# A change to a kernel

A Trainium2 kernel in raw Bass. Each change is traced through the code before it is run; then its result is given, and at the end why.

## The inputs

From the reference program:

~~~python
kernel_name = 'mk_seq_postln_d1_jaxref_r8_ae1b4d'
_drawn_inputs = setup_inputs
def setup_inputs(seed: int=0):
    np.random.seed(seed)
    _w = jnp.asarray
    def _L0_attn_setup():
        import jax, jax.numpy as jnp
        import numpy as np
        D_MODEL = 256
        H = 16
        D_K = D_MODEL // H
        key = jax.random.key(seed)
        ks = jax.random.split(key, 9)
        b, n, d = (2, 256, D_MODEL)
        s = 1.0 / np.sqrt(d)
        return {'x': jax.random.normal(ks[0], (b, n, d), jnp.float32), 'Wq': jax.random.normal(ks[1], (d, d), jnp.float32) * s, 'bq': jax.random.normal(ks[2], (d,), jnp.float32) * 0.01, 'Wk': jax.random.normal(ks[3], (d, d), jnp.float32) * s, 'bk': jax.random.normal(ks[4], (d,), jnp.float32) * 0.01, 'Wv': jax.random.normal(ks[5], (d, d), jnp.float32) * s, 'bv': jax.random.normal(ks[6], (d,), jnp.float32) * 0.01, 'Wo': jax.random.normal(ks[7], (d, d), jnp.float32) * s, 'bo': jax.random.normal(ks[8], (d,), jnp.float32) * 0.01}
    _L0_attn_in = _L0_attn_setup()
    def _L0_ffn_setup():
        import jax, jax.numpy as jnp
        import numpy as np
        B, S, H = (1, 128, 256)
        F = 128
        E = 16
        K = 2
        NS = 1
        ROUTE_SCALE = 1.0
        key = jax.random.key(seed)
        ks = jax.random.split(key, 8)
        def w(k, shape, fan_in):
            return jax.random.normal(k, shape, jnp.float32) * fan_in ** (-0.5)
        return {'hidden_states': jax.random.normal(ks[0], (B, S, H), jnp.float32), 'gate_w': w(ks[1], (H, E), H), 'expert_bias': jnp.zeros((E,), jnp.float32), 'shared_gate_w': w(ks[2], (H, F * NS), H), 'shared_up_w': w(ks[3], (H, F * NS), H), 'shared_down_w': w(ks[4], (F * NS, H), F * NS), 'experts_gate_up': w(ks[5], (E, H, 2 * F), H), 'experts_down': w(ks[6], (E, F, H), F)}
    _L0_ffn_in = _L0_ffn_setup()
    _d = {'L0_attn_x': _L0_attn_in['x'], 'L0_attn_Wq': _L0_attn_in['Wq'], 'L0_attn_bq': _L0_attn_in['bq'], 'L0_attn_Wk': _L0_attn_in['Wk'], 'L0_attn_bk': _L0_attn_in['bk'], 'L0_attn_Wv': _L0_attn_in['Wv'], 'L0_attn_bv': _L0_attn_in['bv'], 'L0_attn_Wo': _L0_attn_in['Wo'], 'L0_attn_bo': _L0_attn_in['bo'], 'L0_ffn_gate_w': _L0_ffn_in['gate_w'], 'L0_ffn_expert_bias': _L0_ffn_in['expert_bias'], 'L0_ffn_shared_gate_w': _L0_ffn_in['shared_gate_w'], 'L0_ffn_shared_up_w': _L0_ffn_in['shared_up_w'], 'L0_ffn_shared_down_w': _L0_ffn_in['shared_down_w'], 'L0_ffn_experts_gate_up': _L0_ffn_in['experts_gate_up'], 'L0_ffn_experts_down': _L0_ffn_in['experts_down']}
    _x0 = _d['L0_attn_x']
    _d['L0_attn_x'] = jax.random.normal(jax.random.fold_in(jax.random.key(seed), 1), (4, 1024, 256), dtype=_x0.dtype)
    del _x0
    return _d
def setup_inputs(seed=0):
    import zlib
    import numpy as np
    out = dict(_drawn_inputs(seed))
    spreads = {'L0_ffn_expert_bias': (0.0, 0.1)}
    factors = {'L0_attn_bq': 8.0, 'L0_attn_bk': 8.0}
    for name, (base, spread) in spreads.items():
        noise = np.random.default_rng([zlib.crc32(name.encode()), seed]).standard_normal(out[name].shape)
        drawn = base * np.exp(spread * noise) if base else spread * noise
        out[name] = jnp.asarray(drawn.astype(out[name].dtype))
    for name, factor in factors.items():
        out[name] = (out[name] * factor).astype(out[name].dtype)
    return out
~~~

## The kernel

This version passes the check below. Parts that the changes do not touch are left out, as marked.

~~~python
from contextlib import ExitStack
import numpy as np
import concourse.bass as bass
from concourse import mybir
F32 = mybir.dt.float32
BF16 = mybir.dt.bfloat16
I32 = mybir.dt.int32
U32 = mybir.dt.uint32
ALU = mybir.AluOpType
ACT = mybir.ActivationFunctionType
AX = mybir.AxisListType
CONSTANTS = 6
P = 128
B, N, D = 4, 1024, 256
H, DK = 16, 16
DC = D // P
GH = 4
GROUPS = H // GH
GW = GH * DK
STEPS = B * GROUPS
CH = 512
HALVES = N // CH
CT = CH // P
NT = N // P
TILES = B * NT
E, F, TOPK = 16, 128, 2
EPS = 1e-5
NEG = -1e30
PRODUCTS = [(0, 0), (0, 1), (1, 0), (0, 2), (2, 0), (1, 1)]
KS = len(PRODUCTS) * DK
KM = KS + 3
# ... lines 32 to 35 left out
MAXES = []
for qt in range(NT):
    for half in range(qt // CT + 1):
        w = min(CH, (qt + 1) * P - half * CH)
        heads = 4 if w == P else 2 if w == 2 * P else 1
        MAXES += [(qt, h, heads, half, w) for h in range(0, GH, heads)]
NM = len(MAXES)
# ... lines 43 to 45 left out
def unit_width(u):
    qc, kt = UNITS[u]
    return CH - max(0, P * (kt - CT * qc))
def attention_order():
    main = [("scores", 0, 0), ("scores", 0, 1), ("weigh", -1, 0)]
    for u in range(NU - 1):
        main += [("scores", u + 1, 0), ("scores", u + 1, 1), ("weigh", u, 0)]
# ... lines 53 to 55 left out
    for item, c in zip(main, cost):
        order.append(item)
        if item == ("scores", 1, 1):
# ... lines 59 to 64 left out
        while n < NM and (spent + pieces[n] / 2) / sum(pieces) <= done / sum(cost):
# ... lines 66 to 70 left out
    assert n == NM
# ... lines 72 to 89 left out
        return None, 0
    at += len(RING_USERS)
    while not present(RING_USERS[at], second, False):
        at -= len(RING)
    return RING_USERS[at], 1
EARLY = [("max", n) for n in range(NM)]
EARLY.insert(NM0 + TURN_AFTER, ("turn_max", 0))
EARLY_BANKS = [6, 7]
EARLY_CHUNKS = 3
def early_share(c, g):
    slot = (c - (2 * B - EARLY_CHUNKS)) * 6 + g
    if slot < 0:
        return []
    per = len(EARLY) / (6 * EARLY_CHUNKS)
    return list(range(round(slot * per), round((slot + 1) * per)))
SECTIONS = 2
CHUNKS = B * HALVES
SEC_CHUNKS = CHUNKS // SECTIONS
SEC_TILES = TILES // SECTIONS
SEC_BLOCKS = SEC_TILES * TOPK + E
SEC_PAIRS = SEC_BLOCKS // 2
SEC_ROWS = SEC_BLOCKS * P
PAIRS = SECTIONS * SEC_PAIRS
FILLS = 4
ZEROS = 1024
ZSLOTS = 5
def wait_count(eng, sem, value):
    if isinstance(value, int) and value <= 0:
        return
    eng.wait_ge(sem, value)
def wait_apart(eng, sem, value, waited):
    eng.wait_ge(sem, value)
    eng.sem_inc(waited, 1)
def staggered(eng, stages, count, base=0, turns=None, until=None, beside=None):
    lag = max(b for b, _ in stages)
    def turn(t, k2, r):
        for behind, stage in stages:
            if isinstance(t, int) and not base <= t - behind < base + count:
                continue
            stage(t - behind, k2 + (r - behind) // 2, (r - behind) % 2)
    low, high = turns or (base, base + count + lag)
    start = max(base + lag + 2, low)
    start += start % 2
    end = min(base + count, high, until or high) // 2 * 2
    if start >= end:
        start = end = high
    for t in range(low, start):
        turn(t, t // 2, t % 2)
    if start < end:
        with eng.Fori(start // 2, end // 2) as j:
            turn(2 * j, j, 0)
            turn(2 * j + 1, j, 1)
    for t in range(end, high):
        turn(t, t // 2, t % 2)
        if beside is not None:
            beside(t)
def build(nc, x, xT, Wq, bq, Wk, bk, Wv, bv, Wo, bo, gate_w, expert_bias, sg_w, su_w, sd_w, gu_w, down_w, out):
    with ExitStack() as ctx:
        def sb(name, shape, dt):
            return ctx.enter_context(nc.sbuf_tensor(name, shape, dt))
        def sem(name):
            return ctx.enter_context(nc.semaphore(name))
        def dram(name, shape, dt):
            return nc.dram_tensor(name, shape, dt, kind="Internal").ap()
        qk_parts = dram("qk_parts", (2, 3, B * D, N), BF16)
        y_sorted = [dram(f"y_sorted{g}", (SEC_ROWS, D), F32) for g in range(SECTIONS)]
        z_sorted = [dram(f"z_sorted{g}", (SEC_ROWS, D), F32) for g in range(SECTIONS)]
        ps = ctx.enter_context(nc.psum_tensor("ps", [P, 8, CH], F32))
        wqk = sb("wqk", [P, 2, DC, D], F32)
        wv = sb("wv", [P, DC, D], F32)
        wo = sb("wo", [P, DC, D], F32)
        bqk = sb("bqk", [P, 2, DC], F32)
        bv_all = sb("bv_all", [P, D], F32)
        bo_all = sb("bo_all", [P, D], F32)
        gate = sb("gate", [P, DC, E], F32)
        ebias = sb("ebias", [P, E], F32)
        wsg = sb("wsg", [P, DC, F], F32)
        wsu = sb("wsu", [P, DC, F], F32)
        wsd = sb("wsd", [P, D], F32)
        wgu = sb("wgu", [P, E, DC, 2 * F], F32)
# ... lines 170 to 176 stand in the diff
        iota_blk = sb("iota_blk", [P, SEC_BLOCKS], F32)
        minus_half = sb("minus_half", [P, CT], F32)
        v_all = sb("v_all", [P, STEPS, NT, GW], F32)
        y_all = v_all[:, :, :, :].rearrange("p a b c -> p (a b c)").rearrange("p (t d) -> p t d", d=D)
        a_all = sb("a_all", [P, STEPS, NT, GW], F32)
        sh_all = a_all[:, :, :, :].rearrange("p a b c -> p (a b c)").rearrange("p (t d) -> p t d", d=D)
        stacks = sb("stacks", [P, 2, 2, GH, N], BF16)
        yT_all = stacks[:, :, :, :, :].rearrange("p a b c d -> p (a b c d)").bitcast(F32) \
            .rearrange("p (c t) -> p c t", c=DC)
        work = sb("work", [P, 8192], F32)
        def piece(at, *dims):
            n = int(np.prod(dims))
            v = work[:, at:at + n]
            if len(dims) == 2:
                v = v.rearrange("p (a b) -> p a b", b=dims[1])
            if len(dims) == 3:
                v = v.rearrange("p (a b c) -> p a b c", b=dims[1], c=dims[2])
            return v
        wqk_loaded = [sem("wq_loaded"), sem("wk_loaded")]
        bqk_loaded = sem("bqk_loaded")
        wv_loaded = sem("wv_loaded")
        bv_loaded = sem("bv_loaded")
        const_ready = sem("const_ready")
        const_zeroed = sem("const_zeroed")
        dve_waited = sem("dve_waited")
        pool_waited = sem("pool_waited")
        third = wgu[:, :, :, :].rearrange("p e c n -> p (e c n)")[:, 0:2 * GH * N // 2].bitcast(BF16) \
            .rearrange("p (s h t) -> p s h t", s=2, h=GH)
        qs = [stacks[:, 0, 0], stacks[:, 1, 0], third[:, 0]]
        ks = [stacks[:, 0, 1], stacks[:, 1, 1], third[:, 1]]
        ones_ready = sem("ones_ready")
        vg_ready = sem("vg_ready")
        stack_loaded = [sem(f"stack_loaded{r}") for r in range(STACKS)]
        def load_stacks(sp, i, r):
            for n, (qp, kp) in enumerate(PRODUCTS):
                for s, (dst, part) in enumerate(((qs, qp), (ks, kp))):
                    sp.dma_start(dst[r][n * DK:(n + 1) * DK],
                                 qk_parts[s, part, bass.ds(i * GW, GW), :]
                                 .rearrange("(h d) t -> d h t", d=DK)).then_inc(stack_loaded[r], 16)
        held = ctx.enter_context(ExitStack())
        vg = [held.enter_context(nc.sbuf_tensor(f"vg{r}", [P, NT, GH, 32], F32)) for r in range(2)]
        vg.append(work[:, 6144:7168].rearrange("p (t h e) -> p t h e", t=NT, h=GH))
        oT = [held.enter_context(nc.sbuf_tensor(f"oT{r}", [P, CH], F32)) for r in range(2)]
        mT = [held.enter_context(nc.sbuf_tensor(f"mT{r}", [3 * GH, CH], BF16)) for r in range(2)]
        recip = held.enter_context(nc.sbuf_tensor("recip", [P, CT, GH], F32))
        m_neg = held.enter_context(nc.sbuf_tensor("m_neg", [P, NT, GH], F32))
        m_neg_late = held.enter_context(nc.sbuf_tensor("m_neg_late", [P, CT, GH], F32))
        m_rest = held.enter_context(nc.sbuf_tensor("m_rest", [P, NT, GH], F32))
        m_parts = held.enter_context(nc.sbuf_tensor("m_parts", [P, NT, 3, GH], BF16))
        m_loaded = [sem(f"m_loaded{r}") for r in range(2)]
        score_max_ready = sem("score_max_ready")
        reduced = sem("reduced")
        m_step = sem("m_step")
        m_ready = [sem(f"m_ready{r}") for r in range(2)]
        mT_ready = [sem(f"mT_ready{r}") for r in range(2)]
        mT_copied = [sem(f"mT_copied{r}") for r in range(2)]
        def values(pool, i, r):
            pool.tensor_copy(vg[r][:, :, :, 0:DK],
                             v_all[:, bass.ds(i, 1)].rearrange("p a t (h e) -> p (a t) h e", e=DK))\
                .then_inc(vg_ready, 1)
        def piece_scores(pe, i, r, n, bank):
# ... lines 238 to 248 stand in the diff
            dst = ps[0:3 * GH, bank, :].bitcast(BF16)
            for t in range(CT):
                mm = pe.transpose(dst[:, t * P:(t + 1) * P],
                                  m_parts[:, qc * CT + t].rearrange("p r h -> p (r h)"), ident_b[:, :])
            mm.then_inc(mT_ready[qc], 1)
# ... lines 254 to 262 stand in the diff
            dve.tensor_copy(mT[qc][:, :], ps[0:3 * GH, bank, :].bitcast(BF16)[:, 0:CH]).then_inc(mT_copied[qc], 1)
        def max_parts(dve, i, qc):
            tiles = slice(qc * CT, (qc + 1) * CT)
            done = 7 * i + 3 * qc
            dve.wait_ge(reduced, NM * i + (NM if qc else NM0))
            if qc:
                dve.tensor_tensor(m_neg[:, tiles, :], m_neg[:, tiles, :], m_neg_late[:, :, :], ALU.min)\
                    .then_inc(m_step, 1)
                done += 1
                dve.wait_ge(m_step, done)
            wait_count(dve, mT_ready[qc], i)
            dve.tensor_copy(m_parts[:, tiles, 0, :], m_neg[:, tiles, :]).then_inc(m_step, 1)
            dve.wait_ge(m_step, done + 1)
            dve.tensor_tensor(m_rest[:, tiles, :], m_neg[:, tiles, :], m_parts[:, tiles, 0, :],
                              ALU.subtract).then_inc(m_step, 1)
            dve.wait_ge(m_step, done + 2)
            dve.tensor_copy(m_parts[:, tiles, 1, :], m_rest[:, tiles, :]).then_inc(m_step, 1)
            dve.wait_ge(m_step, done + 3)
            dve.tensor_tensor(m_parts[:, tiles, 2, :], m_rest[:, tiles, :], m_parts[:, tiles, 1, :],
                              ALU.subtract).then_inc(m_ready[qc], 1)
        def load_max(sp, i, r, qc):
            sp.wait_ge(mT_copied[qc], i + 1)
            for part in range(3):
                sp.dma_start(qs[r][KS + part:KS + part + 1, :, qc * CH:(qc + 1) * CH],
                             mT[qc][part * GH:(part + 1) * GH, :]).then_inc(m_loaded[qc], 16)
        with ExitStack() as c1:
            xt = [piece(1024 * i, DC, CH) for i in range(2)]
            rest = [piece(2048 + 512 * t, CH) for t in range(4)]
            parts = [piece(4096 + 768 * t, 768).bitcast(BF16).rearrange("p (r t) -> p r t", r=3) for t in range(4)]
            xt_loaded = [sem(f"xt_loaded{i}") for i in range(2)]
            proj_ready = [sem(f"proj_ready{t}") for t in range(4)]
            hi_ready = sem("hi_ready")
            rest_ready = [sem(f"rest_ready{t}") for t in range(4)]
            mid_ready = sem("mid_ready")
            lo_ready = sem("lo_ready")
            stored = [sem(f"stored{t}") for t in range(4)]
            v_ready = [sem(f"v_ready{i}") for i in range(2)]
            v_copied = [sem(f"v_copied{i}") for i in range(2)]
            big_loaded = sem("big_loaded")
            xT_v = xT.rearrange("(c p) t -> p c t", p=P)
            blk = c1.enter_context(nc.Block())
            @blk.sync
            def _(sp):
                def load(c, b, half):
                    wait_count(sp, v_ready[1], c - 1)
                    sp.dma_start(xt[half], xT_v[:, :, bass.ds(c * CH, CH)]).then_inc(xt_loaded[half], 16)
                def store(c, b, half):
                    for t in range(4):
                        sp.wait_ge(lo_ready, c * 4 + t + 1)
                        sp.dma_start(
                            qk_parts[t // 2, :, bass.ds(b * D + (t % 2) * P, P), half * CH:(half + 1) * CH]
                            .rearrange("r p t -> p r t"), parts[t]).then_inc(stored[t], 16)
                staggered(sp, [(0, load), (1, store)], CHUNKS, turns=(0, 4))
                for t in range(4):
                    sp.wait_ge(stored[t], 16 * HALVES)
                load_stacks(sp, 0, 0)
                staggered(sp, [(0, load), (1, store)], CHUNKS, turns=(4, 8))
                load_stacks(sp, 1, 1)
                load_max(sp, 0, 0, 0)
                store(CHUNKS - 1, B - 1, 1)
                for t in range(4):
                    sp.wait_ge(stored[t], 16 * CHUNKS)
            @blk.gpsimd
# ... lines 326 to 332 stand in the diff
                pool.wait_ge(const_zeroed, 6)
                pool.affine_select(out=ident[:, :], in_=ident[:, :], compare_op=ALU.not_equal, fill=1.0, base=0,
# ... lines 335 to 341 stand in the diff
                for r in range(2):
                    pool.memset(vg[r][:, :, :, DK:32], 1.0).then_inc(ones_ready, 1)
                pool.iota(iota_e[:, :], [[1, E]], base=0, channel_multiplier=0,
                          allow_small_or_imprecise_dtypes=True).then_inc(const_ready, 1)
                pool.iota(iota_blk[:, :], [[1, SEC_BLOCKS]], base=0, channel_multiplier=0,
                          allow_small_or_imprecise_dtypes=True).then_inc(const_ready, 1)
                def low(c, b, half):
                    for t in range(4):
                        pool.wait_ge(mid_ready, c * 4 + t + 1)
                        pool.tensor_tensor(parts[t][:, 2, :], rest[t], parts[t][:, 1, :],
                                           ALU.subtract).then_inc(lo_ready, 1)
                staggered(pool, [(0, low)], CHUNKS)
                for i in range(2):
                    pool.wait_ge(v_copied[i], HALVES)
                values(pool, 0, 0)
            @blk.scalar
            def _(act):
                for i, (w, bias) in enumerate(((Wq, bq), (Wk, bk))):
                    act.dma_start(wqk[:, i], w.rearrange("(c p) n -> p c n", p=P)).then_inc(wqk_loaded[i], 16)
                    act.dma_start(bqk[:, i], bias).then_inc(bqk_loaded, 16)
                act.dma_start(wv[:, :, :], Wv.rearrange("(c p) n -> p c n", p=P)).then_inc(wv_loaded, 16)
                act.dma_start(bv_all[:, :], bv.partition_broadcast(P)).then_inc(bv_loaded, 16)
                act.dma_start(bo_all[:, :], bo.partition_broadcast(P)).then_inc(big_loaded, 16)
                act.dma_start(ebias[:, :], expert_bias.partition_broadcast(P)).then_inc(big_loaded, 16)
                act.dma_start(wo[:, :, :], Wo.rearrange("(c p) n -> p c n", p=P)).then_inc(big_loaded, 16)
                act.dma_start(gate[:, :, :], gate_w.rearrange("(c p) n -> p c n", p=P)).then_inc(big_loaded, 16)
                act.dma_start(wsg[:, :, :], sg_w.rearrange("(c p) n -> p c n", p=P)).then_inc(big_loaded, 16)
                act.dma_start(wsu[:, :, :], su_w.rearrange("(c p) n -> p c n", p=P)).then_inc(big_loaded, 16)
                act.dma_start(wsd[:, :], sd_w).then_inc(big_loaded, 16)
                act.dma_start(wdn[:, :, :], down_w.rearrange("e p n -> p e n")).then_inc(big_loaded, 16)
                act.wait_ge(bqk_loaded, 32)
                def high(c, t):
                    act.wait_ge(proj_ready[t], c + 1)
                    wait_count(act, stored[t], 16 * c)
                    act.activation(parts[t][:, 0, :], ps[:, t, :], ACT.Identity,
                                   bias=bqk[:, t // 2, t % 2:t % 2 + 1]).then_inc(hi_ready, 1)
                def middle(c, t):
                    act.wait_ge(rest_ready[t], c + 1)
                    act.activation(parts[t][:, 1, :], rest[t], ACT.Copy).then_inc(mid_ready, 1)
                def split(c, b, half):
                    high(c, 0)
                    for t in range(1, 4):
                        high(c, t)
                        middle(c, t - 1)
                    middle(c, 3)
                staggered(act, [(0, split)], CHUNKS)
                act.wait_ge(big_loaded, 16 * 8)
            @blk.vector
            def _(dve):
                for r in range(STACKS):
                    dve.memset(ks[r][KS:KM], 1.0).then_inc(ones_ready, 1)
                dve.wait_ge(bqk_loaded, 32)
                dve.wait_ge(bv_loaded, 16)
                def early(c, g):
                    for k in early_share(c, g):
                        what, n = EARLY[k]
                        if what == "max":
                            piece_maximum(dve, 0, n, EARLY_BANKS[k % 2])
                            if n == NM0 - 1:
                                max_parts(dve, 0, 0)
                        else:
                            copy_maxima(dve, 0, 0, EARLY_BANKS[k % 2])
                def take(c, b, half):
                    for t in range(4):
                        if isinstance(c, int):
                            early(c, t)
                        dve.wait_ge(hi_ready, c * 4 + t + 1)
                        dve.scalar_tensor_tensor(rest[t], ps[:, t, :], bqk[:, t // 2, t % 2:t % 2 + 1],
                                                 parts[t][:, 0, :], ALU.add, ALU.subtract)\
                            .then_inc(rest_ready[t], 1)
                    for i in range(2):
                        dve.wait_ge(v_ready[i], c + 1)
                        for j in range(2):
                            tile = half * CT + 2 * i + j
                            ins = dve.tensor_tensor(
                                v_all[:, bass.ds(b * GROUPS, GROUPS), tile, :],
                                ps[:, 4 + i, j * D:(j + 1) * D].rearrange("p (g e) -> p g e", g=GROUPS),
                                bv_all[:, :].rearrange("p (g e) -> p g e", g=GROUPS), ALU.add)
                        ins.then_inc(v_copied[i], 1)
                        if isinstance(c, int):
# ... lines 422 to 424 left out
            def _(pe):
                def early(c, g):
                    for k in early_share(c, g):
# ... lines 428 to 430 left out
                        if k >= 2:
                            what, n = EARLY[k - 2]
                            pe.wait_ge(*((reduced, n + 1) if what == "max" else (mT_copied[0], 1)))
# ... lines 434 to 438 left out
                def project(c, b, half):
                    pe.wait_ge(xt_loaded[half], 16 * b + 16)
                    for t in range(4):
# ... lines 442 to 444 left out
                        for h in range(DC):
                            mm = pe.matmul(ps[:, t, :], wqk[:, t // 2, h, (t % 2) * P:(t % 2 + 1) * P],
                                           xt[half][:, h, :], start=(h == 0), stop=(h == DC - 1))
                        mm.then_inc(proj_ready[t], 1)
                        if isinstance(c, int):
                            early(c, t)
                    for i in range(2):
# ... lines 452 to 454 left out
                        for j in range(2):
                            tt = 2 * i + j
                            for h in range(DC):
                                mm = pe.matmul(ps[:, 4 + i, j * D:(j + 1) * D],
                                               xt[half][:, h, tt * P:(tt + 1) * P], wv[:, h, :],
                                               start=(h == 0), stop=(h == DC - 1))
                        mm.then_inc(v_ready[i], 1)
# ... lines 462 to 464 left out
        with ExitStack() as c2:
            probs = piece(0, PSLOTS * GH, CH)
            zero = piece(7168, ZEROS)
            SCORE_BANK, OUT_BANK = 0, 6
# ... lines 469 to 505 left out
            def _(pool):
                pool.memset(vg[2][:, :, :, DK:32], 1.0).then_inc(ones_ready, 1)
                pool.memset(zero, 0.0).then_inc(zero_ready, 1)
                def mask(i, u):
                    off = P * (UNITS[u][1] - CT * UNITS[u][0])
                    s = (u % PSLOTS) * GH
                    wait_apart(pool, exp_done, 2 * (NU * i + u) + 2, pool_waited)
                    blk_ = probs[:, s:s + GH, off:off + P]
                    pool.affine_select(out=blk_, in_=blk_, compare_op=ALU.is_ge, fill=0.0, base=0,
                                       pattern=[[0, GH], [1, P]], channel_multiplier=-1).then_inc(masked, 1)
                def step(i, r, more=True):
                    for u in DIAG[:CT]:
                        mask(i, u)
# ... lines 519 to 521 left out
                    for u in DIAG[CT:]:
                        mask(i, u)
# ... lines 524 to 532 left out
            def _(act):
                def exp(i, u):
                    off = CH - unit_width(u)
                    s = (u % PSLOTS) * GH
                    wait_count(act, pv_done, NU * i + u - PSLOTS + 1)
                    for pair in range(2):
                        act.wait_ge(score_ready, 2 * (NU * i + u) + pair + 1)
                        act.activation(probs[:, s + 2 * pair:s + 2 * pair + 2, off:CH],
                                       ps[:, SCORE_BANK + 2 * pair:SCORE_BANK + 2 * pair + 2, off:CH],
                                       ACT.Exp, scale=float(DK) ** -0.5).then_inc(exp_done, 1)
# ... lines 543 to 559 left out
            def _(dve):
                def normalise(i, qc):
# ... lines 562 to 566 left out
                    dve.tensor_tensor(a_all[:, bass.ds(i, 1), qc * CT:(qc + 1) * CT, :]
                                      .rearrange("p a t (h e) -> p (a t) h e", e=DK), o[:, :, :, 0:DK],
                                      recip[:, :, :].unsqueeze(3).broadcast_to((P, CT, GH, DK)), ALU.mult)\
# ... lines 570 to 590 left out
            def _(pe):
                def scores(i, r, u, pair):
                    qc, kt = UNITS[u]
                    off = CH - unit_width(u)
# ... lines 595 to 597 left out
                    for h in (2 * pair, 2 * pair + 1):
                        mm = pe.matmul(ps[:, SCORE_BANK + h, off:CH], ks[r][0:KM, h, kt * P:(kt + 1) * P],
                                       qs[r][0:KM, h, qc * CH + off:(qc + 1) * CH], start=True, stop=True)
                    mm.then_inc(score_ready, 1)
                def weigh(i, r, u):
                    qc, kt = UNITS[u]
                    off = CH - unit_width(u)
                    s = (u % PSLOTS) * GH
# ... lines 606 to 611 left out
                    for h in range(GH):
                        mm = pe.matmul(ps[32 * h:32 * h + 32, OUT_BANK, off:CH], vg[r][:, kt, h, :],
                                       probs[:, s + h, off:CH], start=(kt == 0), stop=(kt == CT * (qc + 1) - 1))
                    mm.then_inc(pv_done, 1)
                def ring_free(i, item, first, last, second=False):
# ... lines 617 to 620 left out
                    if what == "max":
                        wait_count(pe, reduced, NM * (i + 1 - ago) + n + 1)
# ... lines 623 to 626 left out
                def turn_out(i, qc):
                    pe.wait_ge(o_copied, 2 * i + qc + 1)
                    for t in range(CT):
                        mm = pe.transpose(ps[:, ring_bank(("turn_out", qc, 0)), t * P:(t + 1) * P],
                                          oT[qc][:, t * P:(t + 1) * P], ident[:, :])
                    mm.then_inc(oT_ready, 1)
                def step(i, k3, r, first=False, last=False, second=False):
                    pe.wait_ge(vg_ready, i + 1)
                    for item in ORDER:
# ... lines 636 to 638 left out
                        if what == "scores":
                            scores(i, r, n, pair)
# ... lines 641 to 665 left out
        scores_all = sb("scores_all", [P, TILES, E], F32)
        chosen = sb("chosen", [P, TOPK, TILES], F32)
        weight = sb("weight", [P, TOPK, TILES], F32)
        row_of = sb("row_of", [P, TOPK, TILES], U32)
        block_expert = sb("block_expert", [P, SECTIONS * SEC_BLOCKS], U32)
        with ExitStack() as c3:
# ... lines 672 to 674 left out
            attnT = [piece(2048 + 1024 * r, DC, CH) for r in range(2)]
            xr = [piece(4096 + 1024 * r, CT, D) for r in range(2)]
            res = [piece(6144 + 1024 * r, CT, D) for r in range(2)]
            yT = [small(f"yT{r}", [P, DC, CH]) for r in range(2)]
# ... lines 679 to 780 left out
            def _(sp):
# ... lines 782 to 785 left out
                sp.dma_start(wgu[:, :, :, :].rearrange("p e c n -> p (e c) n"),
                             gu_w.rearrange("e (c p) n -> p (e c) n", p=P)).then_inc(wgu_loaded, 16)
                staggered(sp, [(0, load_x)], CHUNKS, turns=(2, CHUNKS))
                for g in range(SECTIONS):
# ... lines 790 to 794 left out
                    staggered(sp, [(0, load_rows)], SEC_PAIRS, base=g * SEC_PAIRS)
# ... lines 796 to 801 left out
            def _(pool):
                def add_bias(c, b, r):
                    pool.wait_ge(x_loaded[r], 16 * b + 16)
                    pool.tensor_tensor(xr[r], xr[r], bo_all[:, :].unsqueeze(1).broadcast_to((P, CT, D)),
                                       ALU.add).then_inc(xb_ready, 1)
                def deviation(c, b, r):
                    wait_apart(pool, moments_ready, CT * c + CT, pool_waited)
                    pool.tensor_scalar(rstd[r][:, :], moments[r][:, :, 1], EPS, None, ALU.add).then_inc(rstd_step, 1)
# ... lines 810 to 825 left out
                def second_deviation(c):
                    r = c % 2
                    pool.wait_ge(moments2_ready, CT * c + CT)
                    pool.tensor_scalar(rstd2[r][:, :], moments2[r][:, :, 1], EPS, None, ALU.add)\
# ... lines 830 to 858 left out
            def _(act):
# ... lines 860 to 871 left out
                def copy_y(c, b, r):
# ... lines 873 to 876 left out
                    act.activation(yT_all[:, :, bass.ds(c * CH, CH)], yT[r][:, :, :], ACT.Copy).then_inc(yT_saved, 1)
                def exp(c, b, r):
                    act.wait_ge(logit_ready, c + 1)
                    wait_count(act, route_step, RS * (c - 1) + 1)
                    act.activation(enl[:, :, :], ps[:, 6, 0:CT * E].rearrange("p (t e) -> p t e", e=E), ACT.Exp,
                                   scale=-1.0).then_inc(enl_ready, 1)
# ... lines 883 to 924 left out
            def _(dve):
                def residual(c, b, r):
# ... lines 927 to 929 left out
                    for i in range(2):
                        dve.wait_ge(wo_ready, 2 * c + i + 1)
                        ins = dve.tensor_tensor(res[r][:, 2 * i:2 * i + 2, :],
                                                ps[:, 2 + i, :].rearrange("p (t d) -> p t d", d=D),
                                                xr[r][:, 2 * i:2 * i + 2, :], ALU.add)
                    ins.then_inc(res_ready, 1)
# ... lines 936 to 938 left out
                    wait_apart(dve, stats_ready, CT * c + CT, dve_waited)
                    for t in range(CT):
                        dve.bn_aggr(moments[r][:, t, :], stats[:, t, :]).then_inc(moments_ready, 1)
                def norm(c, b, r):
                    dve.wait_ge(rstd_ready, c + 1)
                    for t in range(CT):
                        ins = dve.tensor_scalar(res[r][:, t, :], res[r][:, t, :],
                                                moments[r][:, t, 0:1], rstd[r][:, t:t + 1], ALU.subtract, ALU.mult)
                    ins.then_inc(y_ready, 1)
                def route(c, b, r):
                    tiles = bass.ds(c * CT, CT)
                    dve.wait_ge(enl_ready, c + 1)
                    dve.tensor_scalar(biased[:, :, :], enl[:, :, :], 1.0, None, ALU.add).then_inc(route_step, 1)
# ... lines 952 to 954 left out
                    dve.tensor_tensor(biased[:, :, :], scores_all[:, tiles, :],
                                      ebias[:, :].unsqueeze(1).broadcast_to((P, CT, E)), ALU.add)\
                        .then_inc(route_step, 1)
                    wait_apart(dve, route_step, RS * c + 3, dve_waited)
                    for t in range(CT):
                        dve.max(top[:, t, :], biased[:, t, :]).then_inc(route_step, 1)
                    wait_apart(dve, route_step, RS * c + 3 + CT, dve_waited)
# ... lines 962 to 967 left out
                def link(ins):
                    links[0] += 1
                    ins.then_inc(chain, 1)
# ... lines 971 to 973 left out
                def pick_experts(g):
# ... lines 975 to 979 left out
                    dve.tensor_tensor(pick_b[:, :, :], pick[0], pick[1], ALU.add).then_inc(picked, 1)
                def weights(g):
                    prod = run[0]
                    for j in range(TOPK):
                        link(dve.tensor_tensor(prod, pick[j], scores_all[:, tiles_of(g), :], ALU.mult))
                        link(dve.tensor_reduce(top_s[:, j, :], prod, AX.X, ALU.add))
                    link(dve.tensor_tensor(sum_s, top_s[:, 0, :], top_s[:, 1, :], ALU.add))
                    link(dve.tensor_scalar(sum_s, sum_s, 1e-20, None, ALU.add))
# ... lines 988 to 990 left out
                def expert_ends(g):
# ... lines 992 to 994 left out
                    while s < SEC_TILES:
                        dve.tensor_copy(run[1 - at][:, 0:s, :], run[at][:, 0:s, :]).then_inc(chain, 1)
                        links[0] += 1
                        link(dve.tensor_tensor(run[1 - at][:, s:SEC_TILES, :], run[at][:, s:SEC_TILES, :],
                                               run[at][:, 0:SEC_TILES - s, :], ALU.add))
# ... lines 1000 to 1002 left out
                    link(dve.tensor_scalar(cnt_i[0], total, float(P - 1), None, ALU.add))
# ... lines 1004 to 1007 left out
                    while s < E:
                        dve.tensor_copy(cnt[a + 1][:, 0:s], cnt[a][:, 0:s]).then_inc(chain, 1)
                        links[0] += 1
                        link(dve.tensor_tensor(cnt[a + 1][:, s:E], cnt[a][:, s:E], cnt[a][:, 0:E - s], ALU.add))
# ... lines 1012 to 1015 left out
                def rows(g, up_to, first):
                    count = ps[:, COUNT_BANK, :].rearrange("p (j t e) -> p j t e", j=2, e=E)
                    base, prod = up_to, run[1]
                    link(dve.tensor_tensor(base, base, count[:, 1], ALU.subtract))
                    dve.tensor_tensor(base, base, count[:, 0], ALU.add).then_inc(counts_used, 1)
                    dve.wait_ge(counts_used, g + 1)
                    link(dve.tensor_tensor(base, base, first.unsqueeze(1).broadcast_to((P, SEC_TILES, E)), ALU.add))
                    for j in range(TOPK):
                        link(dve.tensor_tensor(prod, pick[j], base, ALU.mult))
                        link(dve.tensor_reduce(row_f[:, j, :], prod, AX.X, ALU.add))
                    dve.tensor_copy(row_of[:, :, tiles_of(g)], row_f).then_inc(rows_ready, 1)
                def block_experts(g, ends):
                    link(dve.tensor_tensor(over, iota_blk[:, :].unsqueeze(2).broadcast_to((P, SEC_BLOCKS, E)),
                                           ends.unsqueeze(1).broadcast_to((P, SEC_BLOCKS, E)), ALU.is_ge))
                    link(dve.tensor_reduce(before_blk, over, AX.X, ALU.add))
# ... lines 1031 to 1038 left out
                def shared_add(c):
                    for i in range(2):
# ... lines 1041 to 1043 left out
                        dve.tensor_tensor(sh_all[:, tiles, :], y_all[:, tiles, :],
                                          ps[:, 2 + i, :].rearrange("p (t d) -> p t d", d=D),
                                          ALU.add).then_inc(shared_done, 1)
# ... lines 1047 to 1056 left out
                def combine(u):
# ... lines 1058 to 1062 left out
                    dve.scalar_tensor_tensor(a[:, t, :], z[:, 0, :], weight[:, 0, u:u + 1], sh_all[:, u, :],
                                             ALU.mult, ALU.add).then_inc(first_added, 1)
                    dve.wait_ge(first_added, u + 1)
                    dve.scalar_tensor_tensor(a[:, t, :], z[:, 1, :], weight[:, 1, u:u + 1], a[:, t, :],
                                             ALU.mult, ALU.add).then_inc(both_added, 1)
# ... lines 1068 to 1071 left out
                def second_norm(u):
# ... lines 1073 to 1076 left out
                    ins = dve.tensor_scalar(a, a, moments2[c % 2][:, t, 0:1],
                                            rstd2[c % 2][:, t:t + 1], ALU.subtract, ALU.mult)
                    if t == CT - 1:
                        ins.then_inc(out_ready, 1)
# ... lines 1081 to 1129 left out
            def _(pe):
                def turn_attn(c, b, r):
                    pe.wait_ge(attn_ready, c + 1)
                    wait_count(pe, aT_copied, c)
                    for h in range(DC):
                        for t in range(CT):
                            mm = pe.transpose(ps[:, h, t * P:(t + 1) * P], attn[r][:, t, h * P:(h + 1) * P],
                                              ident[:, :])
                    mm.then_inc(aT_ready, 1)
                def project(c, b, r):
                    pe.wait_ge(aT_copied, c + 1)
                    wait_count(pe, res_ready, c)
                    for i in range(2):
                        for t in (2 * i, 2 * i + 1):
                            for h in range(DC):
                                mm = pe.matmul(ps[:, 2 + i, (t % 2) * D:(t % 2 + 1) * D],
                                               attnT[r][:, h, t * P:(t + 1) * P], wo[:, h, :],
                                               start=(h == 0), stop=(h == DC - 1))
                        mm.then_inc(wo_ready, 1)
                def turn_y(c, b, r):
                    pe.wait_ge(y_ready, c + 1)
                    wait_count(pe, yT_copied, c)
                    for h in range(DC):
                        for t in range(CT):
                            mm = pe.transpose(ps[:, 4 + h, t * P:(t + 1) * P], res[r][:, t, h * P:(h + 1) * P],
                                              ident[:, :])
                    mm.then_inc(yT_ready, 1)
                def logits(c, b, r):
                    pe.wait_ge(yT_copied, c + 1)
                    wait_count(pe, enl_ready, c)
                    for t in range(CT):
                        for h in range(DC):
                            mm = pe.matmul(ps[:, 6, t * E:(t + 1) * E], yT[r][:, h, t * P:(t + 1) * P], gate[:, h, :],
                                           start=(h == 0), stop=(h == DC - 1))
                    mm.then_inc(logit_ready, 1)
# ... lines 1165 to 1170 left out
                def shared_gate_up(c, b, r):
                    pe.wait_ge(yT_saved, c + 1)
                    for w, bank, s, used in ((wsg, 4 * r, gate_ready, gact_ready),
                                             (wsu, 4 * r + 1, up_ready, hid_ready)):
                        wait_count(pe, used, c - 1)
                        for h in range(DC):
                            mm = pe.matmul(ps[:, bank, :], w[:, h, :], yT_all[:, h, bass.ds(c * CH, CH)],
                                           start=(h == 0), stop=(h == DC - 1))
                        mm.then_inc(s, 1)
                def shared_down(c, b, r):
                    pe.wait_ge(hid_ready, c + 1)
                    for i in range(2):
                        wait_count(pe, shared_done, 2 * c + i - 1)
                        for t in (2 * i, 2 * i + 1):
                            mm = pe.matmul(ps[:, 2 + i, (t % 2) * D:(t % 2 + 1) * D],
                                           gact[r][:, t * P:(t + 1) * P], wsd[:, :], start=True, stop=True)
                        mm.then_inc(down_ready, 1)
# ... lines 1188 to 1192 left out
                def turn_rows(n, k2, r):
                    pe.wait_ge(ys_loaded[r], 16 * k2 + 16)
                    wait_count(pe, ysT_copied, n - 1)
                    for h in range(DC):
                        for k in range(2):
                            mm = pe.transpose(ps[:, r, (2 * h + k) * P:(2 * h + k + 1) * P],
                                              ys[r][:, k, h * P:(h + 1) * P], ident[:, :])
                    mm.then_inc(ysT_ready, 1)
                def gate_up(n, k2, r):
                    pe.wait_ge(ysT_copied, n + 1)
                    wait_count(pe, hx_ready, n - 1)
                    for k in range(2):
                        e = picks["gate_up"][k]
                        for h in range(DC):
                            mm = pe.matmul(ps[:, 2 + r, 2 * F * k:2 * F * (k + 1)], ysT[r][:, h, k, :],
                                           wgu[:, bass.ds(e, 1), h, :].squeeze(1), start=(h == 0), stop=(h == DC - 1))
                    mm.then_inc(gu_ready, 1)
                def turn_hidden(n, k2, r):
                    pe.wait_ge(hx_ready, n + 1)
                    wait_count(pe, hxT_copied, n - 1)
                    for k in range(2):
                        mm = pe.transpose(ps[:, 4 + r, k * P:(k + 1) * P], hx[r][:, k, :], ident[:, :])
                    mm.then_inc(hxT_ready, 1)
                def down(n, k2, r):
                    pe.wait_ge(hxT_copied, n + 1)
                    wait_count(pe, z_copied, n - 1)
                    for k in range(2):
                        e = picks["down"][k]
                        mm = pe.matmul(ps[:, 6 + r, D * k:D * (k + 1)], hxT[r][:, k, :],
                                       wdn[:, bass.ds(e, 1), :].squeeze(1), start=True, stop=True)
                    mm.then_inc(z_ready, 1)
# ... lines 1224 to 1255 left out
def kernel(**inputs):
# ... lines 1257 to 1263 left out
    given["xT"] = given["x"].reshape(B * N, D).T
# ... lines 1265 to 1274 left out
    args.append(nc.dram_tensor("out_0", (B, N, D), _mybir.dt.float32, kind="ExternalOutput").ap())
# ... lines 1276 to 1278 left out
~~~

## The check

Each version is built for the chip and then run in the instruction-level simulator with its race detector on. The run must end, and the outputs must be finite and agree with the reference within bounds. A version can fail by a data race, a semaphore race, a deadlock, NaN or inf, wrong values, a read of memory that it has not written, or a refusal by the build. The simulator fills memory that was never written with NaN and refuses most reads of bytes that still belong to an earlier tile.

## Change 1, to the kernel above

~~~diff
--- before.py
+++ after.py
@@ -170,7 +170,7 @@
         wdn = sb("wdn", [P, E, D], F32)
         ident = sb("ident", [P, P], F32)
         ident_b = sb("ident_b", [P, P], BF16)
-        mask_b = sb("mask_b", [P, P], BF16)
+        mask = wgu[:, :, :, :].rearrange("p e c n -> p (e c n)")[:, GH * N + CH:GH * N + 2 * CH]
         before_b = sb("before_b", [P, P], BF16)
         ones_b = sb("ones_b", [P, P], BF16)
         iota_e = sb("iota_e", [P, E], F32)
@@ -238,11 +238,8 @@
             qt, h0, heads, half, w = MAXES[n]
             for m in range(heads):
                 dst = ps[:, bank, m * w:(m + 1) * w]
-                diag = half == qt // CT
                 mm = pe.matmul(dst, qs[r][0:KS, h0 + m, qt * P:(qt + 1) * P],
-                               ks[r][0:KS, h0 + m, half * CH:half * CH + w], start=True, stop=not diag)
-                if diag:
-                    mm = pe.matmul(dst[:, w - P:w], ident_b[:, :], mask_b[:, :], start=False, stop=True)
+                               ks[r][0:KS, h0 + m, half * CH:half * CH + w], start=True, stop=True)
             mm.then_inc(score_max_ready, 1)
         def turn_maxima(pe, i, qc, bank):
             pe.wait_ge(m_ready[qc], i + 1)
@@ -254,9 +251,17 @@
         def piece_maximum(dve, i, n, bank):
             qt, h, heads, half, w = MAXES[n]
             dst = m_neg[:, qt, h:h + heads] if half == 0 else m_neg_late[:, qt - CT, h:h + heads]
-            dve.wait_ge(score_max_ready, NM * i + n + 1)
-            dve.tensor_reduce(dst, ps[:, bank, 0:heads * w].rearrange("p (h k) -> p h k", h=heads), AX.X, ALU.max,
-                              negate=True).then_inc(reduced, 1)
+            if half < qt // CT:
+                dve.wait_ge(score_max_ready, NM * i + n + 1)
+                dve.tensor_reduce(dst, ps[:, bank, 0:heads * w].rearrange("p (h k) -> p h k", h=heads), AX.X, ALU.max,
+                                  negate=True).then_inc(reduced, 1)
+                return
+            wait_apart(dve, score_max_ready, NM * i + n + 1, dve_waited)
+            for m in range(heads):
+                scores = ps[:, bank, m * w:(m + 1) * w]
+                ins = dve.tensor_tensor_reduce(out=scores, in0=scores, in1=mask[:, CH - w:], scale=-1.0, scalar=-NEG,
+                                               op0=ALU.add, op1=ALU.min, accum_out=dst[:, m:m + 1])
+            ins.then_inc(reduced, 1)
         def copy_maxima(dve, i, qc, bank):
             dve.wait_ge(mT_ready[qc], i + 1)
             wait_count(dve, m_loaded[qc], 48 * i)
@@ -326,7 +331,7 @@
             def _(pool):
                 pool.memset(ident[:, :], 0.0).then_inc(const_zeroed, 1)
                 pool.memset(ident_b[:, :], 0.0).then_inc(const_zeroed, 1)
-                pool.memset(mask_b[:, :], 0.0).then_inc(const_zeroed, 1)
+                pool.memset(mask, 0.0).then_inc(const_zeroed, 1)
                 pool.memset(before_b[:, :], 0.0).then_inc(const_zeroed, 1)
                 pool.memset(ones_b[:, :], 1.0).then_inc(const_zeroed, 1)
                 pool.memset(minus_half[:, :], -0.5).then_inc(const_zeroed, 1)
@@ -335,7 +340,7 @@
                                    pattern=[[-1, P]], channel_multiplier=1).then_inc(const_ready, 1)
                 pool.affine_select(out=ident_b[:, :], in_=ident_b[:, :], compare_op=ALU.not_equal, fill=1.0, base=0,
                                    pattern=[[-1, P]], channel_multiplier=1).then_inc(const_ready, 1)
-                pool.affine_select(out=mask_b[:, :], in_=mask_b[:, :], compare_op=ALU.is_ge, fill=NEG, base=0,
+                pool.affine_select(out=mask[:, CH - P:], in_=mask[:, CH - P:], compare_op=ALU.is_ge, fill=NEG, base=0,
                                    pattern=[[-1, P]], channel_multiplier=1).then_inc(const_ready, 1)
                 pool.affine_select(out=before_b[:, :], in_=before_b[:, :], compare_op=ALU.is_ge, fill=1.0, base=0,
                                    pattern=[[-1, P]], channel_multiplier=1).then_inc(const_ready, 1)
~~~

### Trace

1. The hunks in order.
 - Hunk 1: SBUF tensor `mask_b` (bf16, [P, P]) goes. `mask` becomes an fp32 view of `wgu`, columns `GH * N + CH` to `GH * N + 2 * CH`.
 - Hunk 2: `piece_scores` drops the second matmul with `ident_b` and `mask_b`. The score matmul now has `stop=True`.
 - Hunk 3: `piece_maximum` keeps the old reduce when `half < qt // CT`. Otherwise it uses `wait_apart` on `score_max_ready`, then one `tensor_tensor_reduce` per head, in place in the PSUM bank, accumulating into `m_neg` or `m_neg_late`. It touches `dve_waited` and `reduced`.
 - Hunk 4: Pool's memset goes to `mask`.
 - Hunk 5: Pool's `affine_select` goes to `mask[:, CH - P:]`.

2. Place of `mask`. `wgu` is [P, 16, 2, 256], so 8192 fp32 columns per partition. `GH * N + CH` = 4096 + 512 = 4608, and the end is 5120, inside 8192. `third` takes `[:, 0:2 * GH * N // 2]`, which is columns 0 to 4096. The Q and K stacks of slot 2, the memset of `ks[2][KS:KM]` and `load_max` into `qs[2]` all stay below 4096, so none of these overlaps columns 4608 to 5120. Other views of `wgu` in omitted lines cannot be judged. `wgu` is created on the line before the changed block, so the name exists. SBUF use falls by 256 bytes per partition.

3. Does the name `mask` collide? Stage two has `def mask(i, u)`, but inside `def _(pool)`, so it is local to that function. `piece_maximum` and stage one's Pool function read the name of `build`, which is the view. The local `scores` in `piece_maximum` is likewise harmless.

4. Contents of `mask`. The memset zeroes all 512 columns and increments `const_zeroed`. The increments are ident, ident_b, mask, before_b, ones_b and minus_half, six in all, matching `pool.wait_ge(const_zeroed, 6)`. The select then covers the last 128 columns with value p - k: where p - k >= 0 the zero stays, else NEG. Key k after query p gets -1e30, the causal rule of the removed matmul. The number of `const_ready` increments is unchanged.

5. Alignment with the scores, by hand.
 - qt = 0, half = 0: w = 128, heads = 4, `mask[:, 384:]`, all of it the triangle.
 - qt = 1: w = 256, heads = 2, `mask[:, 256:]`, 128 zeros then the triangle. qt = 2: w = 384, one head.
 - qt = 3: w = 512, `mask[:, 0:]`, 384 zeros then the triangle.
 - qt = 4, half = 0: w = 512 and 0 < 1, so the old reduce runs, with no diagonal. qt = 4, half = 1: w = 128, the triangle only.
 - qt = 7, half = 1: w = 1024 - 512 = 512, and keys 896 to 1023 meet the triangle.
 Operands have shape [P, w] on all three sides. `dst[:, m:m + 1]` is [P, 1]. Piece counts are 1, 2, 4, 4 (NM0 = 11), then 5, 6, 8, 8, so NM = 38, and `MAXES` is not altered.

6. Value of the accumulator. With the result `(in0 + in1) * scale`, folded with `min` from `scalar` = 1e30, each visible key gives -s and each masked one about 1e30. The minimum is -max(s), which is what `negate=True` with `max` gave. Every row sees at least key k = p, so the start value never survives. 1e30 is finite in fp32. If scale were applied to `in0` before `op0`, a masked key would give about -1e30 and the minimum would be wrong. The Trainium skill does not state the order of scale in this operation. The signs of `scale`, `scalar=-NEG` and `op1` are consistent only with scaling after the add. This remains the main residual doubt.

7. Legality. `in0` and `out` are PSUM fp32, and `in1` is SBUF fp32. The Trainium skill's PSUM page allows one PSUM tensor input to VectorE and wants 4-byte writes; both hold. All operands start at partition 0. Input and output are the same addresses in the same order, and a PSUM operand excludes the two-port mode, so element k is read before it is written. The slice stays within one bank, because heads * w <= 512.

8. Who orders Pool's write of `mask` before VectorE's first read? VectorE's printed stage-one code has no `const_ready` wait. The first read is in `early` at chunk c = 2B - 3 = 5, since `early_share` is empty below that. By then VectorE has passed `dve.wait_ge(hi_ready, c * 4 + t + 1)` for c = 4. ACT issued `high(4, t)` after `wait_count(act, stored[t], 16 * c)` with 64. SP's store of chunk 3 came after `sp.wait_ge(lo_ready, c * 4 + t + 1)`. `lo_ready` comes from Pool's `low`, issued after the select on `mask`. The GPSIMD page says each core starts an instruction only after its share of the one before, and completion needs all eight cores, so the select has landed. The chain closes without the omitted PE lines. The memset and the select are themselves ordered by the `const_zeroed` wait.

9. Bank reuse. VectorE now also writes the bank. In `early`, PE waits for `(reduced, n + 1)` of `EARLY[k - 2]`, the previous user of the same bank. In stage two, `ring_free` waits `reduced` to `NM * (i + 1 - ago) + n + 1`. Both cover reads and writes that end before `reduced`. Only the last head increments it, but the VectorE queue is strict FIFO and a later instruction follows the earlier ones' drain, so with four heads at qt = 0 the last increment comes after the first three. `reduced` still rises once per piece.

10. Does VectorE see stale results? Within a piece no head reads another head's output. The next reader of `m_neg`, `max_parts`, begins with `dve.wait_ge(reduced, ...)`, 11 or 38 at step 0. The accumulator lands before the increment of the instruction that carries it, and earlier heads' come before that. The VectorE page's warning about a stale same-engine statistic is met by this wait.

11. `wait_apart` increments `dve_waited`, 22 times a step. No printed line waits on `dve_waited`, so its value decides nothing. `reduced` already reaches 608, more than the 352 added. The wait on `score_max_ready` keeps its old threshold.

12. The removed matmul. A head's scores are one matmul with `start=True, stop=True`. Each head has disjoint columns and nothing accumulates later, so clearing the bank's bits costs nothing. VectorE's leftover values in the bank are overwritten by the next `start=True` matmul or a transpose. The `score_max_ready` increment stays on the last matmul.

13. End of life of `mask`. The last reads are the maxima in stage two. The load over `wgu` is issued by SP in stage three, in a later block than these reads, as with `third`, which PE reads in stage two. What precedes the load is partly left out, but its printed place is after both earlier blocks.

14. Weighing. The riskiest new access is VectorE's first read of `mask`, closed by `wait_count(act, stored[t], 16 * c)` with SP's `lo_ready` wait. The in-place PSUM write is closed by the `reduced` waits. What remains is the order of `scale` in the fused operation and unseen uses of the `wgu` columns. The forecast is that the version passes.

Verdict before the run: it passes the check (chance of passing: 83 in 100).

### Result

The version passed the check. It also gave the right result on a Trainium2 chip.

## Why change 1 passed

A near version failed with a data race:

~~~text
RaceCondition: Single-core race (core 0)
WRITE(wgu) without proper synchronization with prior op WRITE(wgu) which is DVE instruction #44, but this WRITE is only synchronized with DVE instructions through #37.
Prior Instruction I-521 : DVE TENSOR_TENSOR_REDUCE_ADD_MIN out=[dt.float32@wgu_set+4096:[[8192, 128], [1, 128]], dt.float32@m_neg_set:[[32, 128], [1, 1]]] in=[dt.float32@ps_set+3072:[[4096, 128], [1, 128]], dt.float32@wgu_set+4992:[[8192, 128], [1, 128]], 1000000000000000000000000000000, -1] isa_opcode=174 verify=True op_name=TENSOR_TENSOR_REDUCE_ADD_MIN rd1_en=True subdim=0 shape=CustomDveShape.TTSS imm2=0.0 row=1 perf_max=0 stateful=False 
[cut]
~~~

From that version to this one:

~~~diff
--- before.py
+++ after.py
@@ -222,5 +222,4 @@
         m_neg = held.enter_context(nc.sbuf_tensor("m_neg", [P, NT, GH], F32))
         m_neg_late = held.enter_context(nc.sbuf_tensor("m_neg_late", [P, CT, GH], F32))
-        masked_scores = wgu[:, :, :, :].rearrange("p e c n -> p (e c n)")[:, GH * N:GH * N + CH]
         m_rest = held.enter_context(nc.sbuf_tensor("m_rest", [P, NT, GH], F32))
         m_parts = held.enter_context(nc.sbuf_tensor("m_parts", [P, NT, 3, GH], BF16))
@@ -260,7 +259,7 @@
             wait_apart(dve, score_max_ready, NM * i + n + 1, dve_waited)
             for m in range(heads):
-                ins = dve.tensor_tensor_reduce(out=masked_scores[:, 0:w], in0=ps[:, bank, m * w:(m + 1) * w],
-                                               in1=mask[:, CH - w:], scale=-1.0, scalar=-NEG, op0=ALU.add,
-                                               op1=ALU.min, accum_out=dst[:, m:m + 1])
+                scores = ps[:, bank, m * w:(m + 1) * w]
+                ins = dve.tensor_tensor_reduce(out=scores, in0=scores, in1=mask[:, CH - w:], scale=-1.0, scalar=-NEG,
+                                               op0=ALU.add, op1=ALU.min, accum_out=dst[:, m:m + 1])
             ins.then_inc(reduced, 1)
         def copy_maxima(dve, i, qc, bank):
~~~

The riskiest place is the elementwise output that each fused reduction must write besides its accumulator. Here it goes to `scores = ps[:, bank, m * w:(m + 1) * w]`, so the heads of one piece write disjoint columns, and `dst[:, m:m + 1]` keeps their accumulators apart. No head needs to wait for another.

The next piece in the same bank is ordered. In the early part PE waits for `(reduced, n + 1)` of `EARLY[k - 2]`, and VectorE then waits for the new `score_max_ready`.

The near version sent every head to `masked_scores[:, 0:w]`. Its message names the earlier write: `wgu` from 4096, 128 wide, from PSUM offset 3072 (bank 6, first head, qt = 0), with `mask` read at 4992 = 4608 + 384. That is DVE #44, while the later write is synchronised only through #37. The later instruction is cut off; likely it is the next head, which writes the same 128 columns with no wait between.

The deciding rule comes from the message: two VectorE writes of the same bytes need a wait or an explicit drain between them, even though they come from one engine. The skill pages warn of same-engine read-after-write. The near version on a chip: not run.

The trace in hindsight. The forecast was right. Step 9 came nearest, with step 12's "Each head has disjoint columns", but that was said of PE's matmuls. Step 10 asked only whether a head reads another's output; no step asked whether two heads write the same bytes, the fault of the near version.

Step 9 is false in "a later instruction follows the earlier ones' drain": the VectorE page says an instruction that is not held starts earlier, and calls the DRAIN no data-visibility fence. Step 10 leans on the same idea for the earlier heads' accumulators.

The result settles step 6's doubt about where `scale` acts. Steps 2 and 13 rested partly on left-out lines. The recounted 11, 38, 22, 352 and 608 hold.

To carry over. When a reduction becomes a fused instruction that also writes a full elementwise output, check where that output lands for every instruction of the loop: each needs its own bytes, or a wait or an explicit drain, even on one engine.
